# A change to a kernel

A Trainium2 kernel in raw Bass. Each change is traced through the code before it is run; then its result is given, and at the end why.

## The inputs

From the reference program:

~~~python
kernel_name = 'mk_hybrid_d1_jaxref_r8_4f498b'
~~~

The reference program's inputs, by name, type and shape:

~~~text
L0_attn_a_residual: float32 [2, 1024, 128]
L0_attn_a_w_fc: float32 [128, 128]
L0_attn_a_w_proj: float32 [128, 128]
L0_attn_a_ln_g: float32 [128]
L0_attn_a_ln_b: float32 [128]
L0_attn_b_Wq: float32 [128, 128]
L0_attn_b_bq: float32 [128]
L0_attn_b_Wk: float32 [128, 128]
L0_attn_b_bk: float32 [128]
L0_attn_b_Wv: float32 [128, 128]
L0_attn_b_bv: float32 [128]
L0_attn_b_Wbeta: float32 [128, 16]
L0_attn_b_bbeta: float32 [16]
L0_attn_b_Wo: float32 [128, 128]
L0_attn_b_bo: float32 [128]
L0_ffn_W1: float32 [8, 128, 512]
L0_ffn_b1: float32 [8, 512]
L0_ffn_W2: float32 [8, 512, 128]
L0_ffn_b2: float32 [8, 128]
~~~

## The kernel

This version passes the check below.

~~~python
from contextlib import ExitStack
import concourse.bass as bass
from concourse import mybir
ALU = mybir.AluOpType
ACT = mybir.ActivationFunctionType
F32 = mybir.dt.float32
AX_X = mybir.AxisListType.X
P = 128
C = 128
NB = 2
BLK = 8
QT_ = 4
NT = 2
NQ = NT * BLK // QT_
GB = P // NB
NE = 8
FF = 512
FC = FF // P
AH = 4
AD = C // AH
NM = 4
H = 16
D = C // H
RV = 10
R = 2 * D
PW = 3 * C + H
SEG = 16
EPS = 1e-5
TINY = 1e-18
ROUND = 2.0 ** 23
ROUND_S = 1.5 * 2.0 ** 23
Y_STAGES = ("bias2", "bias2ed", "project", "out", "outed")
def spread(own, other):
    s, other, n_other, filling = [], list(other), len(other), False
    for n, stage in enumerate(own):
        s.append(stage)
        filling = stage[0] in ("down", "mix") or filling and stage[0] not in ("weigh", "mixed")
        while n_other - len(other) < n_other * (n + 1) // len(own):
            if filling and other[0][0] in Y_STAGES:
                break
            s.append(other.pop(0))
            while other and (s[-1][0] in ("bias2", "out")
                             or s[-1][0] == "turn" and s[-1][1] in "PQ"):
                s.append(other.pop(0))
    return s + other
def attend(q):
    s = []
    for h in range(AH):
        s += [("score", q, h, m) for m in range(NM)]
        if h:
            s += [("mix", q, h - 1, i) for i in range(QT_)]
    return s + [("mix", q, AH - 1, i) for i in range(QT_)] + [("mixed", q)]
def norm(what, q):
    return [("stats", what, q), ("norm", what, q)]
def turn_x(what, q):
    return [("turn", "x", what, q)]
def route(f):
    return [("route", f), ("turn", "w", f), ("bias2", f), ("bias2ed", f)]
def experts(units, more):
    s, before = [], []
    for unit in units:
        own = [("up", *unit, n) for n in range(2 * FC)] + before
        before = [("down", *unit, n) for n in range(2 * QT_)] + [("weigh", *unit)]
        s += spread(own, more.get(unit, []))
    return s + before
def passes(*fs):
    return [(f, e) for f in fs for e in range(NE)]
def project(q):
    return [("project", q, i) for i in range(QT_)] + [("lengths", q)]
def blocks(t, half):
    s = [("block", t, j, part) for j in range(half * QT_, (half + 1) * QT_) for part in range(4)]
    return s + [("block", t, BLK, 3)] * half
def transfers(t):
    return ([("turn", "P", t, n) for n in range(2)] + [("unfold", t, n) for n in range(2)]
            + [("turn", "Q", t, n) for n in range(2)] + [("add", t)])
def chain(t):
    return [("state", t, g) for g in range(GB if t == 0 else GB - 1)]
def turn_states(t):
    return [("turn", "S", t, n) for n in range(2)] + [("carry", 0)] * (t == 0)
def read(t, half):
    return [("read", t, j) for j in range(half * QT_, (half + 1) * QT_)]
def put_out(t, half):
    return [("turn", "O", t, half), ("out", t, half), ("outed", t, half)]
def mingle(*lists):
    at = [((n + 0.5) / len(l), k, n) for k, l in enumerate(lists) for n in range(len(l))]
    return [lists[k][n] for _, k, n in sorted(at)]
def plan():
    def taken(stages, n):
        out = stages[:n]
        del stages[:n]
        return out
    def recur_in(q, a, c):
        return (norm("D", q) + taken(a, 4) + turn_x("D", q) + project(q) + mingle(taken(a, 8), taken(c, 6))
                + [("roots", q)] + mingle(taken(a, 6), taken(c, 6)) + [("keys", q)])
    s = norm("Y", 0) + norm("Z", 0) + turn_x("Z", 0) + attend(0) + norm("F", 0) + turn_x("F", 0)
    s += experts(passes(0), {(0, 0): route(0), (0, 3): norm("Y", 1), (0, 4): norm("Z", 1), (0, 5): turn_x("Z", 1)})
    m = blocks(0, 0)
    a = attend(1)
    s += recur_in(0, a, [])
    s += mingle(taken(a, 12), taken(m, 6)) + a + norm("F", 1) + turn_x("F", 1)
    more = {(1, u): taken(m, 2) for u in range(NE)}
    more[1, 0] += route(1)
    more[1, 5] += norm("Y", 2)
    more[1, 6] += norm("Z", 2)
    more[1, 7] += turn_x("Z", 2)
    s += experts(passes(1), more)
    m += blocks(0, 1)
    a = attend(2)
    s += recur_in(1, a, [])
    s += mingle(taken(a, 12), taken(m, 6)) + a + norm("F", 2) + turn_x("F", 2)
    more = {(2, u): taken(m, 2) for u in range(6)}
    more[2, 0] += route(2)
    c = chain(0)
    more[2, 5] += transfers(0) + norm("Y", 3)
    more[2, 6] = mingle(norm("Z", 3), taken(c, 9))
    more[2, 7] = turn_x("Z", 3) + taken(c, 9)
    s += experts(passes(2), more)
    m += blocks(1, 0)
    a = attend(3)
    s += recur_in(2, a, c)
    s += mingle(taken(a, 12), taken(m, 7)) + a + norm("F", 3) + turn_x("F", 3)
    more = {(3, u): mingle(taken(m, 3), taken(c, 12)) for u in range(3)}
    more[3, 0] += route(3)
    more[3, 3] = turn_states(0) + read(0, 0)[:2]
    more[3, 4] = read(0, 0)[2:] + put_out(0, 0)
    more[3, 5] = norm("F", 4) + read(0, 1)[:2] + put_out(0, 1)[:0]
    more[3, 6] = turn_x("F", 4) + read(0, 1)[2:] + [("route", 4)]
    more[3, 7] = route(4)[1:] + put_out(0, 1)
    s += experts(passes(3), more)
    m += blocks(1, 1)
    c = chain(1)
    more = {(4, 0): norm("D", 3), (4, 1): turn_x("D", 3) + project(3) + [("roots", 3), ("keys", 3)]}
    for u in range(2, NE):
        more[4, u] = taken(m, 3)
    more[4, 7] += transfers(1) + norm("F", 5) + turn_x("F", 5)
    more[5, 0] = mingle(route(5), taken(c, 12))
    for u in range(1, 4):
        more[5, u] = taken(c, 17)
    more[5, 4] = turn_states(1) + read(1, 0)[:2]
    more[5, 5] = read(1, 0)[2:] + put_out(1, 0)
    more[5, 6] = norm("F", 6) + read(1, 1)[:2]
    more[5, 7] = turn_x("F", 6) + [("route", 6)] + read(1, 1)[2:]
    more[6, 0] = route(6)[1:]
    more[6, 1] = put_out(1, 1)
    more[6, 5] = norm("F", 7)
    more[6, 6] = turn_x("F", 7)
    more[6, 7] = route(7)
    s += experts(passes(4, 5, 6, 7), more)
    return s
def layer_kernel(nc, residual, w_fc, w_proj, ln_g, ln_b, Wq, bq, Wk, bk, Wv, bv, Wbeta, bbeta, Wo, bo,
                 W1, b1, W2, b2, out):
    stages = plan()
    def order(*kinds):
        return {s: n for n, s in enumerate(x for x in stages if x[0] in kinds)}
    norm_no = order("norm")
    turn_no = order("turn")
    turns = 2 + len(turn_no)
    y_no = {}
    for s in stages:
        if s[0] == "mix" and s[2] == s[3] == 0:
            y_no["mix", s[1]] = len(y_no)
        elif s[0] in ("bias2", "project", "out"):
            y_no[s] = len(y_no)
        elif s[0] == "down" and s[3] == 0:
            y_no["down", s[1], s[2]] = len(y_no)
    z_no = {s: n for n, s in enumerate(s for s in stages if s[0] == "score" or s[0] == "up" and s[3] % 2 == 0)}
    state_no, unfold_no, read_no = order("state"), order("unfold"), order("read")
    out_no = order("out")
    with ExitStack() as ctx:
        def sb(name, shape):
            return ctx.enter_context(nc.sbuf_tensor(name, [P, *shape], F32))
        def bank(name):
            return ctx.enter_context(nc.psum_tensor(name, [P, 512], F32))
        def sem(name):
            return ctx.enter_context(nc.semaphore(name))
        X = sb("X", [NB * BLK, C])
        w1 = sb("w1", [NE, FF])
        w2 = sb("w2", [NE, FC, C])
        b1_cols = sb("b1_cols", [NE * FC])
        b2_rows = sb("b2_rows", [C])
        table_k = sb("table_k", [NM, AH, P])
        table_v = sb("table_v", [NM, AD])
        gain = sb("gain", [1])
        shift = sb("shift", [1])
        w_in = sb("w_in", [PW])
        b_in = sb("b_in", [PW])
        w_out = sb("w_out", [C])
        b_out = sb("b_out", [C])
        ones = sb("ones", [P])
        ident = sb("ident", [P])
        numbers = sb("numbers", [NE])
        halves = sb("halves", [QT_])
        stat = sb("stat", [2, QT_, 6])
        mv = sb("mv", [2, QT_, 2])
        var_eps = sb("var_eps", [2, QT_])
        rstd = sb("rstd", [2, QT_])
        YN = sb("YN", [4, QT_, C])
        zT = sb("zT", [2, QT_ * P])
        dT = sb("dT", [2, QT_ * P])
        xT = sb("xT", [2, QT_ * P])
        rt = sb("rt", [8, QT_])
        hit = sb("hit", [QT_, NE])
        wt = sb("wt", [4, QT_, NE])
        wT = sb("wT", [2, QT_ * P])
        hid = sb("hid", [2, 4, 512])
        qkvb = sb("qkvb", [BLK, PW])
        nkb = sb("nkb", [BLK, C])
        beta = sb("beta", [QT_, H])
        kn = sb("kn", [3, QT_, H])
        M = sb("M", [R, H, D])
        tmp = sb("tmp", [R, H, D])
        by_q = sb("by_q", [R, H, D])
        dl = sb("dl", [R, H])
        res = sb("res", [NB, BLK, R, H])
        pT = sb("pT", [D, P])
        qT = sb("qT", [D, P])
        first = sb("first", [NB, D])
        unfolded = sb("unfolded", [2, H, D, NB, SEG])
        ST = sb("ST", [D, P])
        S = sb("S", [D, H, D])
        O = sb("O", [BLK, H, D])
        early = M[:, :, :, :].rearrange("p r h e -> p (r h e)")
        wfc, wproj, b1_rows = (early[:, i * C:(i + 1) * C] for i in range(3))
        wfc4 = early[:, 3 * C:(3 + NM) * C].rearrange("p (m h d) -> p m h d", m=NM, h=AH)
        oT = pT
        TB = [bank(f"TB{i}") for i in range(2)]
        ZB = [bank(f"ZB{i}") for i in range(2)]
        YB = [bank(f"YB{i}") for i in range(2)]
        CB = ctx.enter_context(nc.psum_tensor("CB", [P, NB, GB, D], F32))
        x_in = [sem(f"x_in{q}") for q in range(NQ)]
        consts_in = sem("consts_in")
        w_in_in = sem("w_in_in")
        ff_in = sem("ff_in")
        pool_consts = sem("pool_consts")
        ident_ready = sem("ident_ready")
        var_ready = sem("var_ready")
        eps_added = sem("eps_added")
        rstd_ready = sem("rstd_ready")
        norm_ready = sem("norm_ready")
        wfc4_ready = sem("wfc4_ready")
        turn_full = sem("turn_full")
        turn_used = sem("turn_used")
        z_full = sem("z_full")
        z_used = sem("z_used")
        squared = sem("squared")
        y_full = sem("y_full")
        y_used = sem("y_used")
        route_ready = sem("route_ready")
        keys_ready = sem("keys_ready")
        length2_ready = sem("length2_ready")
        roots_ready = sem("roots_ready")
        m_ready = sem("m_ready")
        m_ready_pool = sem("m_ready_pool")
        dl_ready = sem("dl_ready")
        outer_ready = sem("outer_ready")
        by_q_ready = sem("by_q_ready")
        res_ready = sem("res_ready")
        unfold_zeroed = sem("unfold_zeroed")
        unfold_in = [sem(f"unfold_in{i}") for i in range(2)]
        state_full = sem("state_full")
        state_ready = sem("state_ready")
        o_ready = sem("o_ready")
        stored = sem("stored")
        dve_done = sem("dve_done")
        N_SMALL = 7
        def quad(t, q):
            return t[:, q * QT_:(q + 1) * QT_, :]
        def flat(ap):
            return ap.rearrange("p a b -> p (a b)")
        def x_dram(a, q, b):
            t, half = divmod(q, 2)
            return a[b].rearrange("(t g j) c -> t g j c", t=NT, j=BLK)[t, :, half * QT_:(half + 1) * QT_, :]
        def x_rows(q, b):
            return X[b * GB:(b + 1) * GB, q * QT_:(q + 1) * QT_, :]
        def turned(s):
            return 2 + turn_no[s] + 1
        def updates(t, j):
            return t * (BLK - 1) + j
        block = ctx.enter_context(nc.Block())
        @block.sync
        def _(sp):
            for b in range(NB):
                sp.dma_start(x_rows(0, b), x_dram(residual, 0, b)).then_inc(x_in[0], 16)
            sp.dma_start(wfc, w_fc).then_inc(consts_in, 16)
            sp.dma_start(wproj, w_proj).then_inc(consts_in, 16)
            sp.dma_start(gain[:, :], ln_g.rearrange("(c o) -> c o", o=1)).then_inc(consts_in, 16)
            sp.dma_start(shift[:, :], ln_b.rearrange("(c o) -> c o", o=1)).then_inc(consts_in, 16)
            sp.dma_start(b1_rows[0:NE * FC, :], b1.rearrange("e (c p) -> (e c) p", p=P)).then_inc(consts_in, 16)
            sp.dma_start(b2_rows[0:NE, :], b2).then_inc(consts_in, 16)
            sp.dma_start(b_out[0:1, :], bo.rearrange("(o c) -> o c", o=1)).then_inc(consts_in, 16)
            for q in range(1, NQ):
                for b in range(NB):
                    sp.dma_start(x_rows(q, b), x_dram(residual, q, b)).then_inc(x_in[q], 16)
            for e in range(NE):
                sp.dma_start(w1[:, e, :], W1[e]).then_inc(ff_in, 16)
                sp.dma_start(w2[:, e, :, :], W2[e].rearrange("(c p) d -> p c d", p=P)).then_inc(ff_in, 16)
            at = 0
            for w, bias in ((Wq, bq), (Wk, bk), (Wv, bv), (Wbeta, bbeta)):
                n = w.shape[1]
                sp.dma_start(w_in[:, at:at + n], w).then_inc(w_in_in, 16)
                sp.dma_start(b_in[:, at:at + n],
                             bias.rearrange("(o c) -> o c", o=1).broadcast_to([P, n])).then_inc(w_in_in, 16)
                at += n
            sp.dma_start(w_out[:, :], Wo).then_inc(w_in_in, 16)
            def unfold(t, seg):
                n = t * (GB // SEG) + seg
                if n >= 2:
                    was, part = divmod(n - 2, GB // SEG)
                    last = min((part + 1) * SEG, GB if was == 0 else GB - 1) - 1
                    sp.wait_ge(state_full, state_no["state", was, last] + 1)
                sp.wait_ge(turn_used, turned(("turn", "P", t, 1)))
                for h in range(H):
                    sp.dma_start(unfolded[h * D:(h + 1) * D, n % 2, h, :, :, :],
                                 pT[h:P:H, :, :].rearrange("x e (b g) -> x e b g", b=NB)
                                 [:, :, :, seg * SEG:(seg + 1) * SEG]).then_inc(unfold_in[n % 2], 16)
            sp.wait_ge(unfold_zeroed, 1)
            for s in stages:
                if s[0] == "unfold":
                    unfold(s[1], s[2])
                elif s[0] == "state" and s[2] in (SEG, 2 * SEG):
                    unfold(s[1], s[2] // SEG + 1)
            for q in range(NQ):
                sp.wait_ge(y_used, y_no["down", NQ + q, NE - 1] + 1)
                for b in range(NB):
                    sp.dma_start(x_dram(out, q, b), x_rows(q, b)).then_inc(stored, 16)
            sp.wait_ge(stored, 16 * NQ * NB)
        @block.gpsimd
        def _(pool):
            pool.memset(ident[:, :], 1.0).then_inc(pool_consts, 1)
            pool.wait_ge(pool_consts, 1)
            pool.affine_select(out=ident[:, :], in_=ident[:, :], compare_op=ALU.is_equal, fill=0.0, base=0,
                               pattern=[[-1, P]], channel_multiplier=1).then_inc(ident_ready, 1)
            pool.memset(halves[:, :], -0.5).then_inc(pool_consts, 1)
            pool.wait_ge(pool_consts, 2)
            pool.memset(table_k[:, :, :, :], 0.0)
            pool.memset(ones[:, :], 1.0)
            pool.iota(numbers[:, :], pattern=[[1, NE]], base=0, channel_multiplier=0,
                      allow_small_or_imprecise_dtypes=True)
            pool.memset(ST[:, :, 0:P:GB], 0.0).then_inc(pool_consts, 1)
            unfold_set = False
            for s in stages:
                if s[0] == "stats":
                    n = norm_no["norm", s[1], s[2]]
                    pool.wait_ge(var_ready, n + 1)
                    pool.tensor_scalar(var_eps[:, n % 2, :], mv[:, n % 2, :, 1], EPS, 1.0, ALU.add,
                                       ALU.mult).then_inc(eps_added, 1)
                    pool.wait_ge(eps_added, n + 1)
                    pool.tensor_tensor(rstd[:, n % 2, :], var_eps[:, n % 2, :], halves[:, 0:QT_],
                                       ALU.pow).then_inc(rstd_ready, 1)
                elif s[0] == "block" and s[2] < BLK and s[3] >= 2:
                    b, j, part = s[1:]
                    n = b * BLK + j
                    if part == 2 and j:
                        pool.wait_ge(dl_ready, updates(b, j))
                        pool.tensor_tensor(tmp[:, RV:R, :, :],
                                           dl[:, RV:R, :].rearrange("p r (h o) -> p r h o", o=1)
                                           .to_broadcast([P, R - RV, H, D]),
                                           nkb[:, j, :].rearrange("p (o h e) -> p o h e", o=1, h=H)
                                           .to_broadcast([P, R - RV, H, D]), ALU.mult).then_inc(outer_ready, 1)
                    elif part == 3:
                        if j:
                            pool.wait_ge(by_q_ready, n)
                            pool.wait_ge(outer_ready, updates(b, j))
                            pool.tensor_tensor(M[:, RV:R, :, :], M[:, RV:R, :, :], tmp[:, RV:R, :, :],
                                               ALU.add).then_inc(m_ready_pool, 1)
                            pool.wait_ge(m_ready_pool, updates(b, j))
                        pool.wait_ge(m_ready, n + 1)
                        if n:
                            pool.wait_ge(res_ready, n)
                        pool.tensor_tensor(by_q[:, :, :, :].rearrange("p r h e -> p r (h e)"),
                                           M[:, :, :, :].rearrange("p r h e -> p r (h e)"),
                                           qkvb[:, j, 0:C].rearrange("p (o c) -> p o c", o=1)
                                           .to_broadcast([P, R, C]), ALU.mult).then_inc(by_q_ready, 1)
                if not unfold_set and s[0] == "up":
                    unfold_set = True
                    pool.memset(unfolded[:, :, :, :, :, :], 0.0).then_inc(unfold_zeroed, 1)
        @block.tensor
        def _(pe):
            fills = [0]
            def turn(parts, n):
                bank_ = TB[n % 2]
                if n >= 2:
                    pe.wait_ge(turn_used, n - 1)
                for at, ap, rows, cols in parts:
                    last = pe.transpose(bank_[0:rows, at:at + cols], ap, ident[0:cols, 0:cols])
                last.then_inc(turn_full, 1)
            def y_bank(key):
                n = y_no[key]
                if n >= 2:
                    pe.wait_ge(y_used, n - 1)
                return YB[n % 2]
            pe.wait_ge(ident_ready, 1)
            pe.wait_ge(consts_in, 16 * N_SMALL)
            pe.wait_ge(wfc4_ready, 1)
            turn([(m * P, flat(wfc4[:, m, :, :]), P, P) for m in range(NM)], 0)
            turn([(0, wproj, P, P), (P, b1_rows[0:NE * FC, :], P, NE * FC)], 1)
            pe.wait_ge(pool_consts, 3)
            unfolds = 0
            for s in stages:
                kind = s[0]
                if kind == "turn":
                    n = 2 + turn_no[s]
                    what = s[1]
                    if what == "x":
                        k = norm_no["norm", s[2], s[3]]
                        pe.wait_ge(norm_ready, k + 1)
                        turn([(i * P, YN[:, k % 4, i, :], P, P) for i in range(QT_)], n)
                    elif what == "w":
                        pe.wait_ge(route_ready, s[2] + 1)
                        turn([(i * P, wt[:, s[2] % 4, i, :], NE, P) for i in range(QT_)], n)
                    elif what == "P":
                        pe.wait_ge(m_ready, BLK * (s[2] + 1))
                        pe.wait_ge(m_ready_pool, updates(s[2], BLK - 1))
                        turn([(i * P, flat(M[:, D:R, :, 4 * s[3] + i]), P, P) for i in range(4)], n)
                    elif what == "Q":
                        pe.wait_ge(m_ready, BLK * (s[2] + 1))
                        pe.wait_ge(m_ready_pool, updates(s[2], BLK - 1))
                        turn([(i * P, flat(M[:, 4 * s[3] + i, :, :]), P, P) for i in range(4)], n)
                    elif what == "S":
                        pe.wait_ge(state_ready, GB if s[2] == 0 else 2 * GB)
                        turn([(i * P, ST[:, 4 * s[3] + i, :], P, P) for i in range(4)], n)
                    elif what == "O":
                        pe.wait_ge(o_ready, read_no["read", s[2], 4 * s[3] + 3] + 1)
                        turn([(i * P, O[:, 4 * s[3] + i, :, :].rearrange("p h d -> p (h d)"), P, P)
                              for i in range(4)], n)
                elif kind == "score":
                    q, h, m = s[1:]
                    if h == m == 0:
                        pe.wait_ge(turn_used, turned(("turn", "x", "Z", q)))
                    z = z_no[s]
                    if z >= 2:
                        pe.wait_ge(z_used, z - 1)
                    pe.matmul(ZB[z % 2][:, :], table_k[:, m, h, :], zT[:, q % 2, :], start=True,
                              stop=True).then_inc(z_full, 1)
                elif kind == "mix":
                    q, h, i = s[1:]
                    k = q * AH + h
                    if h == i == 0:
                        y_bank(("mix", q))
                    yb = YB[y_no["mix", q] % 2]
                    if i == 0:
                        pe.wait_ge(squared, NM * (k + 1))
                    for m in range(NM):
                        last = pe.matmul(yb[:, i * C + h * AD:i * C + (h + 1) * AD],
                                         hid[:, k % 2, m, i * P:(i + 1) * P], table_v[:, m, :],
                                         start=(m == 0), stop=(m == NM - 1))
                    if h == AH - 1 and i == QT_ - 1:
                        last.then_inc(y_full, 1)
                elif kind == "bias2":
                    f = s[1]
                    pe.wait_ge(turn_used, turned(("turn", "w", f)))
                    yb = y_bank(s)
                    for i in range(QT_):
                        last = pe.matmul(yb[:, i * C:(i + 1) * C], wT[0:NE, f % 2, i * P:(i + 1) * P],
                                         b2_rows[0:NE, :], start=True, stop=True)
                    last.then_inc(y_full, 1)
                elif kind == "up":
                    f, e, n = s[1:]
                    c, half = divmod(n, 2)
                    if e == 0 and n == 0:
                        pe.wait_ge(ff_in, 16 * 2 * NE)
                        pe.wait_ge(turn_used, turned(("turn", "x", "F", f)))
                    z = z_no["up", f, e, 2 * c]
                    if z >= 2 and not half:
                        pe.wait_ge(z_used, z - 1)
                    cols = slice(half * 2 * P, (half + 1) * 2 * P)
                    last = pe.matmul(ZB[z % 2][:, cols], w1[:, e, c * P:(c + 1) * P], xT[:, f % 2, cols],
                                     start=True, stop=True)
                    if half:
                        last.then_inc(z_full, 1)
                elif kind == "down":
                    f, e, n = s[1:]
                    i, half = divmod(n, 2)
                    u = f * NE + e
                    if n == 0:
                        y_bank(("down", f, e))
                        pe.wait_ge(z_used, z_no["up", f, e, 2 * FC - 2] + 1)
                    yb = YB[y_no["down", f, e] % 2]
                    for c in range(half * FC // 2, (half + 1) * FC // 2):
                        last = pe.matmul(yb[:, i * C:(i + 1) * C], hid[:, u % 2, c, i * P:(i + 1) * P],
                                         w2[:, e, c, :], start=(c == 0), stop=(c == FC - 1))
                    if n == 2 * QT_ - 1:
                        last.then_inc(y_full, 1)
                elif kind == "project":
                    q, i = s[1:]
                    if i == 0:
                        pe.wait_ge(w_in_in, 16 * 9)
                        pe.wait_ge(turn_used, turned(("turn", "x", "D", q)))
                    pe.matmul(y_bank(s)[:, 0:PW], dT[:, q % 2, i * P:(i + 1) * P], w_in[:, :], start=True,
                              stop=True).then_inc(y_full, 1)
                elif kind == "add":
                    t = s[1]
                    pe.wait_ge(turn_used, turned(("turn", "Q", t, 1)))
                    if t:
                        pe.wait_ge(state_ready, GB)
                    for b in range(NB):
                        pe.matmul(CB[:, b, :, :], ident[:, :],
                                  qT[:, :, b * GB:(b + 1) * GB].rearrange("p d g -> p g d"),
                                  start=True, stop=True)
                elif kind == "state":
                    t, g = s[1:]
                    n = t * (GB // SEG) + g // SEG
                    if g % SEG == 0:
                        pe.wait_ge(unfold_in[n % 2], 16 * H * (n // 2 + 1))
                    if t or g:
                        pe.wait_ge(state_ready, t * (GB + 1) + g)
                    for b in range(NB):
                        last = pe.matmul(CB[:, b, g, :],
                                         unfolded[:, n % 2, :, :, b, g % SEG].rearrange("p h e -> p (h e)"),
                                         ST[:, :, b * GB + g], start=False, stop=True, skip_group_check=True)
                    last.then_inc(state_full, 1)
                elif kind == "out":
                    b, n = s[1:]
                    pe.wait_ge(turn_used, turned(("turn", "O", b, n)))
                    yb = y_bank(s)
                    for i in range(QT_):
                        pe.matmul(yb[:, i * C:(i + 1) * C], ones[0:1, :], b_out[0:1, :], start=True, stop=False)
                        last = pe.matmul(yb[:, i * C:(i + 1) * C], oT[:, n * QT_ + i, :], w_out[:, :],
                                         start=False, stop=True)
                    last.then_inc(y_full, 1)
        @block.scalar
        def _(act):
            act.wait_ge(pool_consts, 3)
            act.wait_ge(turn_full, 1)
            for h in range(AH):
                rows = slice(h * AD, (h + 1) * AD)
                last = act.activation(table_k[rows, :, h, :], TB[0][rows, :].rearrange("p (m c) -> p m c", m=NM),
                                      ACT.Copy)
            last.then_inc(turn_used, 1)
            act.wait_ge(turn_full, 2)
            act.activation(table_v[:, :, :], TB[1][:, 0:C].rearrange("p (m d) -> p m d", m=NM), ACT.Copy)
            act.activation(b1_cols[:, :], TB[1][:, P:P + NE * FC], ACT.Copy).then_inc(turn_used, 1)
            for s in stages:
                kind = s[0]
                if kind == "turn":
                    n = 2 + turn_no[s]
                    act.wait_ge(turn_full, n + 1)
                    tb = TB[n % 2]
                    four = tb[:, :].rearrange("p (i t) -> p i t", i=4)
                    what = s[1]
                    if what == "x" and s[2] == "Z":
                        act.wait_ge(consts_in, 16 * N_SMALL)
                        ins = act.activation(zT[:, s[3] % 2, :], tb[:, :], ACT.Identity, bias=shift[:, 0:1],
                                             scale=gain[:, 0:1])
                    elif what == "x" and s[2] == "F":
                        ins = act.activation(xT[:, s[3] % 2, :], tb[:, :], ACT.Copy)
                    elif what == "x":
                        ins = act.activation(dT[:, s[3] % 2, :], tb[:, :], ACT.Copy)
                    elif what == "w":
                        ins = act.activation(wT[0:NE, s[2] % 2, :], tb[0:NE, :], ACT.Copy)
                    elif what == "P":
                        ins = act.activation(pT[:, 4 * s[3]:4 * s[3] + 4, :], four, ACT.Copy)
                    elif what == "Q":
                        ins = act.activation(qT[:, 4 * s[3]:4 * s[3] + 4, :], four, ACT.Copy)
                    elif what == "S":
                        ins = act.activation(S[:, 4 * s[3]:4 * s[3] + 4, :, :],
                                             tb[:, :].rearrange("p (d h e) -> p d h e", d=4, h=H), ACT.Copy)
                    elif what == "O":
                        ins = act.activation(oT[:, 4 * s[3]:4 * s[3] + 4, :], four, ACT.Copy)
                    ins.then_inc(turn_used, 1)
                elif kind == "score":
                    q, h, m = s[1:]
                    k = q * AH + h
                    z = z_no[s]
                    act.wait_ge(z_full, z + 1)
                    act.activation(hid[:, k % 2, m, :], ZB[z % 2][:, :], ACT.Relu).then_inc(z_used, 1)
                    for n in range(max(m - 1, 0), m + (m == NM - 1)):
                        act.wait_ge(z_used, z + 1 + n - m)
                        act.activation(hid[:, k % 2, n, :], hid[:, k % 2, n, :], ACT.Square).then_inc(squared, 1)
                elif kind == "up" and s[3] % 2:
                    f, e, c = s[1], s[2], s[3] // 2
                    u = f * NE + e
                    z = z_no["up", f, e, 2 * c]
                    act.wait_ge(z_full, z + 1)
                    n = e * FC + c
                    act.activation(hid[:, u % 2, c, :], ZB[z % 2][:, :], ACT.Relu,
                                   bias=b1_cols[:, n:n + 1]).then_inc(z_used, 1)
                elif kind == "roots":
                    q = s[1]
                    if q:
                        act.wait_ge(keys_ready, q)
                    act.wait_ge(length2_ready, q + 1)
                    act.activation(beta[:, :, :], qkvb[:, (q % 2) * QT_:(q % 2 + 1) * QT_, 3 * C:PW], ACT.Sigmoid)
                    act.activation(kn[:, 1, :, :], kn[:, 0, :, :], ACT.Sqrt).then_inc(roots_ready, 1)
                elif kind == "state":
                    t, g = s[1:]
                    act.wait_ge(state_full, state_no[s] + 1)
                    to = ST[:, :, g + 1:P:GB].rearrange("p d b -> p b d") if g < GB - 1 else first[:, :, :]
                    act.activation(to, CB[:, :, g, :], ACT.Copy).then_inc(state_ready, 1)
                elif kind == "carry":
                    act.wait_ge(turn_full, 2 + turn_no["turn", "S", 0, 1] + 1)
                    act.wait_ge(state_ready, GB)
                    act.activation(ST[:, :, 0:P:GB].rearrange("p d b -> p b d"), first[:, :, :], ACT.Copy)\
                       .then_inc(state_ready, 1)
        @block.vector
        def _(dve):
            links = [0]
            def link(ins):
                links[0] += 1
                ins.then_inc(dve_done, 1)
                dve.wait_ge(dve_done, links[0])
            dve.wait_ge(consts_in, 16 * N_SMALL)
            for m in range(NM):
                last = dve.tensor_copy(wfc4[:, m, :, :], wfc[:, m * AD:(m + 1) * AD]
                                       .rearrange("p (o d) -> p o d", o=1).to_broadcast([P, AH, AD]))
            last.then_inc(wfc4_ready, 1)
            dve.wait_ge(pool_consts, 3)
            for s in stages:
                kind = s[0]
                if kind == "stats":
                    what, q = s[1:]
                    n = norm_no["norm", what, q]
                    if what == "Y":
                        dve.wait_ge(x_in[q], 16 * NB)
                    src = YN[:, norm_no["norm", "Y", q] % 4, :, :] if what == "Z" else quad(X, q % NQ)
                    for i in range(QT_):
                        last = dve.bn_stats(stat[:, n % 2, i, :], src[:, i, :])
                    link(last)
                    for i in range(QT_):
                        last = dve.bn_aggr(mv[:, n % 2, i, :], stat[:, n % 2, i, :])
                    last.then_inc(var_ready, 1)
                elif kind == "norm":
                    what, q = s[1:]
                    n = norm_no[s]
                    src = YN[:, norm_no["norm", "Y", q] % 4, :, :] if what == "Z" else quad(X, q % NQ)
                    dve.wait_ge(rstd_ready, n + 1)
                    old = [t for t in turn_no if t[1] == "x" and norm_no["norm", t[2], t[3]] == n - 4]
                    if old:
                        dve.wait_ge(turn_full, 2 + turn_no[old[0]] + 1)
                    for i in range(QT_):
                        last = dve.tensor_scalar(YN[:, n % 4, i, :], src[:, i, :], mv[:, n % 2, i, 0:1],
                                                 rstd[:, n % 2, i:i + 1], ALU.subtract, ALU.mult)
                    last.then_inc(norm_ready, 1)
                    dve.wait_ge(norm_ready, n + 1)
                    if what == "Y":
                        link(dve.tensor_tensor(flat(quad(X, q)), flat(quad(X, q)), flat(YN[:, n % 4, :, :]),
                                               ALU.add))
                elif kind in ("mixed", "bias2ed", "outed"):
                    if kind == "mixed":
                        y, q = y_no["mix", s[1]], s[1]
                    elif kind == "bias2ed":
                        y, q = y_no["bias2", s[1]], s[1] % NQ
                    else:
                        y, q = y_no["out", s[1], s[2]], 2 * s[1] + s[2]
                    dve.wait_ge(y_full, y + 1)
                    link_to = dve.tensor_tensor(flat(quad(X, q)), flat(quad(X, q)), YB[y % 2][:, :], ALU.add)
                    link_to.then_inc(y_used, 1)
                    dve.wait_ge(y_used, y + 1)
                elif kind == "route":
                    f = s[1]
                    y = YN[:, norm_no["norm", "F", f] % 4, :, :]
                    sm, ab, rd, up_, fl, ng, t8, hh = (rt[:, i, :] for i in range(8))
                    link(dve.tensor_tensor(sm, y[:, :, 0], y[:, :, 1], ALU.add))
                    link(dve.scalar_tensor_tensor(out=ab, in0=sm, scalar=-1.0, in1=sm, op0=ALU.mult, op1=ALU.max))
                    link(dve.tensor_scalar(rd, ab, ROUND, None, ALU.add))
                    link(dve.tensor_scalar(rd, rd, ROUND, None, ALU.subtract))
                    link(dve.tensor_tensor(up_, rd, ab, ALU.is_gt))
                    link(dve.tensor_tensor(fl, rd, up_, ALU.subtract))
                    link(dve.tensor_scalar(ng, sm, 0.0, -2.0, ALU.is_lt, ALU.mult))
                    link(dve.scalar_tensor_tensor(out=hh, in0=ng, scalar=1.0, in1=fl, op0=ALU.add, op1=ALU.mult))
                    link(dve.tensor_scalar(t8, hh, 1.0 / NE, None, ALU.mult))
                    link(dve.tensor_scalar(rd, t8, ROUND_S, None, ALU.add))
                    link(dve.tensor_scalar(rd, rd, ROUND_S, None, ALU.subtract))
                    link(dve.tensor_tensor(up_, rd, t8, ALU.is_gt))
                    link(dve.tensor_tensor(fl, rd, up_, ALU.subtract))
                    link(dve.scalar_tensor_tensor(out=hh, in0=fl, scalar=-float(NE), in1=hh, op0=ALU.mult,
                                                  op1=ALU.add))
                    link(dve.tensor_tensor(hit[:, :, :],
                                           hh.rearrange("p (i o) -> p i o", o=1).to_broadcast([P, QT_, NE]),
                                           numbers[:, :].rearrange("p (o e) -> p o e", o=1)
                                           .to_broadcast([P, QT_, NE]), ALU.is_equal))
                    w = wt[:, f % 4, :, :]
                    link(dve.tensor_scalar(hit[:, :, :], hit[:, :, :], 0.5, None, ALU.mult))
                    if f >= 4:
                        dve.wait_ge(turn_full, 2 + turn_no["turn", "w", f - 4] + 1)
                    dve.tensor_tensor(w[:, :, 1:NE], hit[:, :, 1:NE], hit[:, :, 0:NE - 1], ALU.add)
                    dve.tensor_tensor(w[:, :, 0:1], hit[:, :, 0:1], hit[:, :, NE - 1:NE], ALU.add)\
                       .then_inc(route_ready, 1)
                    dve.wait_ge(route_ready, f + 1)
                elif kind == "weigh":
                    f, e = s[1:]
                    y = y_no["down", f, e]
                    dve.wait_ge(y_full, y + 1)
                    for i in range(QT_):
                        xq = X[:, (f % NQ) * QT_ + i, :]
                        last = dve.scalar_tensor_tensor(out=xq, in0=YB[y % 2][:, i * C:(i + 1) * C],
                                                        scalar=wt[:, f % 4, i, e:e + 1], in1=xq, op0=ALU.mult,
                                                        op1=ALU.add)
                    last.then_inc(y_used, 1)
                    dve.wait_ge(y_used, y + 1)
                elif kind == "project":
                    q, i = s[1:]
                    y = y_no[s]
                    dve.wait_ge(y_full, y + 1)
                    dve.tensor_tensor(qkvb[:, (q % 2) * QT_ + i, :], YB[y % 2][:, 0:PW], b_in[:, :], ALU.add)\
                       .then_inc(y_used, 1)
                    dve.wait_ge(y_used, y + 1)
                elif kind == "lengths":
                    q = s[1]
                    js = slice((q % 2) * QT_, (q % 2 + 1) * QT_)
                    k3 = qkvb[:, js, C:2 * C]
                    t4 = tmp[:, 0:QT_, :, :].rearrange("p a b e -> p (a b e)")
                    link(dve.tensor_tensor(t4.rearrange("p (j c) -> p j c", j=QT_), k3, k3, ALU.mult))
                    dve.tensor_reduce(flat(kn[:, 0, :, :]), t4.rearrange("p (a e) -> p a e", e=D), AX_X, ALU.add)\
                       .then_inc(length2_ready, 1)
                    dve.wait_ge(length2_ready, q + 1)
                elif kind == "keys":
                    q = s[1]
                    js = slice((q % 2) * QT_, (q % 2 + 1) * QT_)
                    k4 = qkvb[:, js, C:2 * C].rearrange("p j (h e) -> p j h e", h=H)
                    dve.wait_ge(roots_ready, q + 1)
                    link(dve.tensor_scalar(kn[:, 1, :, :], kn[:, 1, :, :], TINY, None, ALU.max))
                    link(dve.reciprocal(kn[:, 2, :, :], kn[:, 1, :, :]))
                    link(dve.tensor_tensor(kn[:, 2, :, :], kn[:, 2, :, :], kn[:, 0, :, :], ALU.mult))
                    link(dve.tensor_tensor(kn[:, 2, :, :], kn[:, 2, :, :], kn[:, 1, :, :], ALU.add))
                    link(dve.tensor_scalar(kn[:, 2, :, :], kn[:, 2, :, :], 0.5, 1e-6, ALU.mult, ALU.add))
                    link(dve.reciprocal(kn[:, 2, :, :], kn[:, 2, :, :]))
                    def over_row(a):
                        return a.rearrange("p j (h o) -> p j h o", o=1).to_broadcast([P, QT_, H, D])
                    link(dve.tensor_tensor(k4, k4, over_row(kn[:, 2, :, :]), ALU.mult))
                    link(dve.tensor_scalar(kn[:, 0, :, :], beta[:, :, :], -1.0, None, ALU.mult))
                    dve.tensor_tensor(nkb[:, js, :].rearrange("p j (h e) -> p j h e", h=H), k4,
                                      over_row(kn[:, 0, :, :]), ALU.mult).then_inc(keys_ready, 1)
                    dve.wait_ge(keys_ready, q + 1)
                elif kind == "block":
                    b, j, part = s[1:]
                    m3 = M[:, :, :, :].rearrange("p r h e -> p r (h e)")
                    t3 = tmp[:, :, :, :].rearrange("p r h e -> p r (h e)")
                    if part == 0:
                        if j == 0:
                            link(dve.tensor_copy(dl[:, D:R, :],
                                                 qkvb[:, j, C:2 * C].rearrange("p (h d) -> p d h", h=H)))
                        else:
                            if j > 1:
                                dve.wait_ge(m_ready_pool, updates(b, j - 1))
                            k_j = qkvb[:, j, C:2 * C].rearrange("p (o c) -> p o c", o=1).to_broadcast([P, R, C])
                            link(dve.tensor_tensor(t3, m3, k_j, ALU.mult))
                    elif part == 1:
                        v_j = qkvb[:, j, 2 * C:3 * C].rearrange("p (h d) -> p d h", h=H)
                        if j == 0:
                            link(dve.tensor_scalar(dl[:, 0:D, :], v_j, -1.0, None, ALU.mult))
                        else:
                            link(dve.tensor_reduce(flat(dl[:, :, :]),
                                                   tmp[:, :, :, :].rearrange("p r h e -> p (r h) e"), AX_X, ALU.add))
                            dve.tensor_tensor(dl[:, 0:D, :], dl[:, 0:D, :], v_j, ALU.subtract)\
                               .then_inc(dl_ready, 1)
                            dve.wait_ge(dl_ready, updates(b, j))
                    elif part == 2:
                        if j == 0 and b:
                            dve.wait_ge(turn_full, 2 + turn_no["turn", "Q", b - 1, 1] + 1)
                        to, rows = (M, R) if j == 0 else (tmp, RV)
                        link(dve.tensor_tensor(to[:, 0:rows, :, :],
                                               dl[:, 0:rows, :].rearrange("p r (h o) -> p r h o", o=1)
                                               .to_broadcast([P, rows, H, D]),
                                               nkb[:, j, :].rearrange("p (o h e) -> p o h e", o=1, h=H)
                                               .to_broadcast([P, rows, H, D]), ALU.mult))
                    else:
                        n = b * BLK + j
                        if j:
                            dve.wait_ge(by_q_ready, n)
                            dve.tensor_reduce(flat(res[:, b, j - 1, :, :]),
                                              by_q[:, :, :, :].rearrange("p r h e -> p (r h) e"), AX_X,
                                              ALU.add).then_inc(res_ready, 1)
                            dve.wait_ge(res_ready, n)
                        if j == 0:
                            rows = M[:, D:R, :, :].rearrange("p r h e -> p (r h e)")
                            for e in range(D):
                                diag = rows[:, e * C + e:(e + 1) * C:D]
                                last = dve.tensor_scalar(diag, diag, 1.0, None, ALU.add)
                        elif j < BLK:
                            last = dve.tensor_tensor(m3[:, 0:RV, :], m3[:, 0:RV, :], t3[:, 0:RV, :], ALU.add)
                        if j < BLK:
                            last.then_inc(m_ready, 1)
                            dve.wait_ge(m_ready, n + 1)
                elif kind == "read":
                    b, j = s[1:]
                    if j == 0:
                        dve.wait_ge(turn_used, turned(("turn", "S", b, 1)))
                        if b:
                            dve.wait_ge(turn_full, 2 + turn_no["turn", "O", b - 1, 1] + 1)
                    t4 = tmp[:, 0:D, :, :]
                    back = res[:, b, j, D:R, :].rearrange("p e (o h) -> p o h e", o=1).to_broadcast([P, D, H, D])
                    o_j = O[:, j, :, :].rearrange("p h d -> p d h")
                    link(dve.tensor_tensor(t4, S[:, :, :, :], back, ALU.mult))
                    link(dve.tensor_reduce(o_j, t4, AX_X, ALU.add))
                    dve.tensor_tensor(o_j, o_j, res[:, b, j, 0:D, :], ALU.add).then_inc(o_ready, 1)
                    dve.wait_ge(o_ready, read_no[s] + 1)
_INS = ["L0_attn_a_residual", "L0_attn_a_w_fc", "L0_attn_a_w_proj", "L0_attn_a_ln_g", "L0_attn_a_ln_b",
        "L0_attn_b_Wq", "L0_attn_b_bq", "L0_attn_b_Wk", "L0_attn_b_bk", "L0_attn_b_Wv", "L0_attn_b_bv",
        "L0_attn_b_Wbeta", "L0_attn_b_bbeta", "L0_attn_b_Wo", "L0_attn_b_bo",
        "L0_ffn_W1", "L0_ffn_b1", "L0_ffn_W2", "L0_ffn_b2"]
def kernel(**inputs):
    import numpy as _np
    import concourse.bacc as _bacc
    from concourse import mybir as _mybir
    from concourse.bass_utils import run_bass_kernel_spmd as _run
    nc = _bacc.Bacc("TRN2", target_bir_lowering=False, num_devices=1)
    arrays, args = {}, []
    for name in _INS:
        a = _np.ascontiguousarray(inputs[name])
        arrays[f"in_{name}"] = a
        args.append(nc.dram_tensor(f"in_{name}", a.shape, _mybir.dt.from_np(a.dtype), kind="ExternalInput").ap())
    shape = inputs["L0_attn_a_residual"].shape
    args.append(nc.dram_tensor("out_0", shape, _mybir.dt.float32, kind="ExternalOutput").ap())
    layer_kernel(nc, *args)
    r = _run(nc, [arrays], core_ids=[0])
    return r.results[0]["out_0"]
~~~

## The check

Each version is built for the chip and then run in the instruction-level simulator with its race detector on. The run must end, and the outputs must be finite and agree with the reference within bounds. A version can fail by a data race, a semaphore race, a deadlock, NaN or inf, wrong values, a read of memory that it has not written, or a refusal by the build. The simulator fills memory that was never written with NaN and refuses most reads of bytes that still belong to an earlier tile.

## Change 1, to the kernel above

~~~diff
--- before.py
+++ after.py
@@ -56,12 +56,12 @@
     return [("turn", "x", what, q)]
 def route(f):
     return [("route", f), ("turn", "w", f), ("bias2", f), ("bias2ed", f)]
-def experts(units, more):
+def experts(units, more, after={}):
     s, before = [], []
     for unit in units:
         own = [("up", *unit, n) for n in range(2 * FC)] + before
         before = [("down", *unit, n) for n in range(2 * QT_)] + [("weigh", *unit)]
-        s += spread(own, more.get(unit, []))
+        s += spread(own, more.get(unit, [])) + after.get(unit, [])
     return s + before
 def passes(*fs):
     return [(f, e) for f in fs for e in range(NE)]
@@ -111,41 +111,44 @@
     more = {(2, u): taken(m, 2) for u in range(6)}
     more[2, 0] += route(2)
     c = chain(0)
-    more[2, 5] += transfers(0) + norm("Y", 3)
-    more[2, 6] = mingle(norm("Z", 3), taken(c, 9))
+    more[2, 5] = mingle(more[2, 5], norm("Y", 3))
+    more[2, 6] = transfers(0) + norm("Z", 3)
     more[2, 7] = turn_x("Z", 3) + taken(c, 9)
     s += experts(passes(2), more)
     m += blocks(1, 0)
     a = attend(3)
     s += recur_in(2, a, c)
-    s += mingle(taken(a, 12), taken(m, 7)) + a + norm("F", 3) + turn_x("F", 3)
-    more = {(3, u): mingle(taken(m, 3), taken(c, 12)) for u in range(3)}
+    s += mingle(taken(a, 12), taken(m, 7), taken(c, 4)) + a + norm("F", 3) + turn_x("F", 3)
+    more = {(3, u): mingle(taken(m, 3), taken(c, 13 if u else 1)) for u in range(4)}
     more[3, 0] += route(3)
-    more[3, 3] = turn_states(0) + read(0, 0)[:2]
-    more[3, 4] = read(0, 0)[2:] + put_out(0, 0)
-    more[3, 5] = norm("F", 4) + read(0, 1)[:2] + put_out(0, 1)[:0]
-    more[3, 6] = turn_x("F", 4) + read(0, 1)[2:] + [("route", 4)]
-    more[3, 7] = route(4)[1:] + put_out(0, 1)
+    more[3, 4] = turn_states(0) + read(0, 0)[:2]
+    more[3, 5] = read(0, 0)[2:] + put_out(0, 0)
+    more[3, 6] = norm("F", 4) + read(0, 1)[:3]
+    more[3, 7] = read(0, 1)[3:] + turn_x("F", 4) + [("route", 4)]
     s += experts(passes(3), more)
     m += blocks(1, 1)
     c = chain(1)
-    more = {(4, 0): norm("D", 3), (4, 1): turn_x("D", 3) + project(3) + [("roots", 3), ("keys", 3)]}
-    for u in range(2, NE):
+    s += norm("D", 3)
+    more = {}
+    after = {(4, 0): turn_x("D", 3) + project(3) + [("roots", 3)]}
+    more[4, 1] = route(4)[1:] + [("keys", 3)] + put_out(0, 1)
+    for u in range(2, 7):
         more[4, u] = taken(m, 3)
-    more[4, 7] += transfers(1) + norm("F", 5) + turn_x("F", 5)
-    more[5, 0] = mingle(route(5), taken(c, 12))
-    for u in range(1, 4):
-        more[5, u] = taken(c, 17)
-    more[5, 4] = turn_states(1) + read(1, 0)[:2]
-    more[5, 5] = read(1, 0)[2:] + put_out(1, 0)
-    more[5, 6] = norm("F", 6) + read(1, 1)[:2]
-    more[5, 7] = turn_x("F", 6) + [("route", 6)] + read(1, 1)[2:]
-    more[6, 0] = route(6)[1:]
+    last = m.pop()
+    after[4, 6] = m + transfers(1)
+    more[4, 7] = norm("F", 5) + [last] + turn_x("F", 5)
+    more[5, 0] = mingle(taken(c, 10), route(5))
+    for u in range(1, 6):
+        more[5, u] = taken(c, 12)
+    more[5, 5] = c + turn_states(1) + read(1, 0)[:2]
+    more[5, 6] = read(1, 0)[2:] + put_out(1, 0)
+    more[5, 7] = norm("F", 6) + read(1, 1)[:1] + turn_x("F", 6) + [("route", 6)]
+    more[6, 0] = route(6)[1:] + read(1, 1)[1:]
     more[6, 1] = put_out(1, 1)
     more[6, 5] = norm("F", 7)
     more[6, 6] = turn_x("F", 7)
     more[6, 7] = route(7)
-    s += experts(passes(4, 5, 6, 7), more)
+    s += experts(passes(4, 5, 6, 7), more, after)
     return s
 def layer_kernel(nc, residual, w_fc, w_proj, ln_g, ln_b, Wq, bq, Wk, bk, Wv, bv, Wbeta, bbeta, Wo, bo,
                  W1, b1, W2, b2, out):
@@ -257,6 +260,7 @@
         res_ready = sem("res_ready")
         unfold_zeroed = sem("unfold_zeroed")
         unfold_in = [sem(f"unfold_in{i}") for i in range(2)]
+        unfold_in_pool = [sem(f"unfold_in_pool{i}") for i in range(2)]
         state_full = sem("state_full")
         state_ready = sem("state_ready")
         o_ready = sem("o_ready")
@@ -276,6 +280,17 @@
             return 2 + turn_no[s] + 1
         def updates(t, j):
             return t * (BLK - 1) + j
+        def unfold(engine, done, t, seg, heads):
+            n = t * (GB // SEG) + seg
+            if n >= 2:
+                was, part = divmod(n - 2, GB // SEG)
+                last = min((part + 1) * SEG, GB if was == 0 else GB - 1) - 1
+                engine.wait_ge(state_full, state_no["state", was, last] + 1)
+            engine.wait_ge(turn_used, turned(("turn", "P", t, 1)))
+            for h in heads:
+                engine.dma_start(unfolded[h * D:(h + 1) * D, n % 2, h, :, :, :],
+                                 pT[h:P:H, :, :].rearrange("x e (b g) -> x e b g", b=NB)
+                                 [:, :, :, seg * SEG:(seg + 1) * SEG]).then_inc(done[n % 2], 16)
         block = ctx.enter_context(nc.Block())
         @block.sync
         def _(sp):
@@ -302,23 +317,12 @@
                              bias.rearrange("(o c) -> o c", o=1).broadcast_to([P, n])).then_inc(w_in_in, 16)
                 at += n
             sp.dma_start(w_out[:, :], Wo).then_inc(w_in_in, 16)
-            def unfold(t, seg):
-                n = t * (GB // SEG) + seg
-                if n >= 2:
-                    was, part = divmod(n - 2, GB // SEG)
-                    last = min((part + 1) * SEG, GB if was == 0 else GB - 1) - 1
-                    sp.wait_ge(state_full, state_no["state", was, last] + 1)
-                sp.wait_ge(turn_used, turned(("turn", "P", t, 1)))
-                for h in range(H):
-                    sp.dma_start(unfolded[h * D:(h + 1) * D, n % 2, h, :, :, :],
-                                 pT[h:P:H, :, :].rearrange("x e (b g) -> x e b g", b=NB)
-                                 [:, :, :, seg * SEG:(seg + 1) * SEG]).then_inc(unfold_in[n % 2], 16)
             sp.wait_ge(unfold_zeroed, 1)
             for s in stages:
                 if s[0] == "unfold":
-                    unfold(s[1], s[2])
+                    unfold(sp, unfold_in, s[1], s[2], range(0, H, 2))
                 elif s[0] == "state" and s[2] in (SEG, 2 * SEG):
-                    unfold(s[1], s[2] // SEG + 1)
+                    unfold(sp, unfold_in, s[1], s[2] // SEG + 1, range(0, H, 2))
             for q in range(NQ):
                 sp.wait_ge(y_used, y_no["down", NQ + q, NE - 1] + 1)
                 for b in range(NB):
@@ -371,6 +375,10 @@
                                            M[:, :, :, :].rearrange("p r h e -> p r (h e)"),
                                            qkvb[:, j, 0:C].rearrange("p (o c) -> p o c", o=1)
                                            .to_broadcast([P, R, C]), ALU.mult).then_inc(by_q_ready, 1)
+                elif s[0] == "unfold":
+                    unfold(pool, unfold_in_pool, s[1], s[2], range(1, H, 2))
+                elif s[0] == "state" and s[2] in (SEG, 2 * SEG):
+                    unfold(pool, unfold_in_pool, s[1], s[2] // SEG + 1, range(1, H, 2))
                 if not unfold_set and s[0] == "up":
                     unfold_set = True
                     pool.memset(unfolded[:, :, :, :, :, :], 0.0).then_inc(unfold_zeroed, 1)
@@ -501,7 +509,8 @@
                     t, g = s[1:]
                     n = t * (GB // SEG) + g // SEG
                     if g % SEG == 0:
-                        pe.wait_ge(unfold_in[n % 2], 16 * H * (n // 2 + 1))
+                        pe.wait_ge(unfold_in[n % 2], 16 * H // 2 * (n // 2 + 1))
+                        pe.wait_ge(unfold_in_pool[n % 2], 16 * H // 2 * (n // 2 + 1))
                     if t or g:
                         pe.wait_ge(state_ready, t * (GB + 1) + g)
                     for b in range(NB):
~~~

### Trace

1. The hunks, in order.
   - `experts` gains `after`, appended behind a unit's spread list.
   - `plan`, pass 2: `norm("Y", 3)` moves into a mingle, and `transfers(0)` moves to (2,6).
   - `plan`, pass 3: `chain(0)` is dealt out differently, and the reads and `put_out` move one unit later.
   - `plan`, passes 4 to 6: `norm("D", 3)`, project 3, `route(4)[1:]`, `put_out(0, 1)`, the end of `blocks(1, 1)`, `transfers(1)`, part of `chain(1)` and the reads of t=1 move.
   - New semaphores `unfold_in_pool[0..1]`.
   - `unfold` becomes a shared function. SP issues even heads and GpSimd issues odd heads into `unfolded` from `pT`.
   - GpSimd gains two branches that call it.
   - TensorE waits on both semaphore pairs, `16 * H // 2` per use.

2. `after`: a unit's own list is 8 ups, then the previous unit's 8 downs and its weigh. Appended stages therefore come after a closed down group. `after[4, 0]` holds `project(3)`; unit (4,0) starts with `before=[]`, so no down bank is open. The y numbering follows the stage list on both TensorE and VectorE, so this closes.

3. Pass 2. `m` holds 17 stages after `blocks(0, 1)`. Six go to the attend mingle and ten to units 0 to 4, leaving `block(0,8,3)` for unit 5. `transfers(0)` in unit 6 comes after every `m_ready` and `m_ready_pool` increment of t=0, and its wait for `m_ready` 8 can be met.

4. Does pass 3 place all of `chain(0)`? It has 64 states. Nine go to (2,7), 12 to the two mingles of `recur_in`, 4 beside attend 3, 1 to (3,0), then 13, 13 and the last 12. The sum is 9+12+4+1+38 = 64. `turn_states(0)` follows at (3,4), and its wait for `state_ready` 64 is met. `blocks(1, 0)` has 16 stages: 7, 3, 3, 3, 0. They end before the reads at (3,4), so `tmp` is not shared between a half-done block and a read.

5. Norm numbering at the end: Y3=11, Z3=12, D2=13, F3=14, F4=15, D3=16, F5=17, F6=18, F7=19. D3 reuses the YN slot of 12 and waits for Z3's turn, which is earlier in the list. F6 waits for F3's turn, also earlier. Each stats is followed by its own norm, so `stat[n % 2]` and `mv[n % 2]` stay paired.

6. Unit (4,1) has seven extra stages over 17 own stages. `bias2` falls at n=4, and `bias2ed` follows at once. `keys` and the O turn fall inside the downs, and `out` is held back by `filling` until the weigh. The y groups do not cross. `last = m.pop()`: 17−15 leaves `block(1,7,3)` and `block(1,8,3)`. The first precedes `transfers(1)`, which gives `m_ready` 16 and `m_ready_pool` 14. The second only reduces `by_q` into `res` and leaves M alone.

7. Could GpSimd's DMA writes to `unfolded` race with its own `memset(unfolded)`? GpSimd waits on no `unfold_zeroed`. Behind the memset come later var_eps instructions, each followed by `pool.wait_ge(eps_added, n + 1)`, and several such waits lie before the first unfold. The ordering rests on each core finishing its share of the memset before its share of the later instruction; the Trainium skill's GPSIMD page says a core starts the next instruction after its share of the last, and an instruction completes when all eight cores are done. The chain closes it.

8. Semaphore counts of the split. Eight DMAs of 16 give 128 per use on each of `unfold_in[n % 2]` and `unfold_in_pool[n % 2]`, and `16 * H // 2` is 128. For n=2 the issuer first waits for `state_full` of state (0,15), which TensorE reaches only after both n=0 waits. No two uses of one semaphore are in flight together. GpSimd's waits name only earlier stages, so its in-order queue adds no cycle. For `pT`, the alias `oT` is rewritten by O turns only after the chain of that t has waited for all of its unfolds, provided the whole chain is in the list.

9. Is all of `chain(1)` in the list? `GB` is 128/2 = 64, so `chain(1)` has 63 states, g=0..62. `more[5, 0] = mingle(taken(c, 10), route(5))` takes g=0..9. The loop `for u in range(1, 6): more[5, u] = taken(c, 12)` runs u=1: g=10..21; u=2: 22..33; u=3: 34..45; u=4: 46..57; u=5: the remaining five, 58..62. `taken` deletes them from `c`, which is now empty.

10. The next line is `more[5, 5] = c + turn_states(1) + read(1, 0)[:2]`. It assigns rather than adds, and `c` is `[]`. The five stages stored by u=5 are overwritten. Does any other line emit g=58..62? None does; `c` is not read again and `experts` reads only `more` and `after`.

11. Does the missing tail stop the build by a lookup? `unfold` for t=1 looks up `state_no` for (0,47), (0,63), (1,15) and (1,31), all present. State (1,62) is never looked up, so instruction generation goes through.

12. Who waits on those states? For the S turn of t=1, TensorE runs `pe.wait_ge(state_ready, GB if s[2] == 0 else 2 * GB)`, which is 128. The increments are 64 from t=0, 1 from `carry`, and 58 from t=1 (g=0..57), or 123 in all. ScalarE is the only writer of `state_ready`. At the S turn ScalarE waits for `turn_full`, which TensorE has not given, and VectorE's `read(1,0)` waits for `turn_used` of that turn. TensorE never passes the wait. SP then waits for the `y_used` of the last downs for ever.

13. Weighing: the split of the unfolds, the `pT` alias and the moved norms close on the printed waits. The overwritten `more[5, 5]` is certain on every schedule: `state_ready` ends at 123 against a wait for 128. The run is expected to stop in pass 5 with TensorE waiting at the first S turn of t=1, before any output is stored.

Verdict before the run: it deadlocks (chance of passing: 3 in 100).

### Result

The version deadlocked.

~~~text
DeadlockException: Deadlock detected!
simulate(): machine quiescent with 21 timeline(s) still parked — deadlock:
  core 0 I-175: parked on SemWait { wait: SyncWait { sync_type: semaphore, id: 120, ant_name: Some("y_used"), wait_mode: sem_ge_imm, wait_value: Some(78), wait_reg: None }, receive_overhead_ns: 0 }
  core 0 I-2938: parked on SemWait { wait: SyncWait { sync_type: semaphore, id: 137, ant_name: Some("state_ready"), wait_mode: sem_ge_imm, wait_value: Some(128), wait_reg: None }, receive_overhead_ns: 12 }
  core 0 I-4563: parked on SemWait { wait: SyncWait { sync_type: semaphore, id: 114, ant_name: Some("turn_full"), wait_mode: sem_ge_imm, wait_value: Some(35), wait_reg: None }, receive_overhead_ns: 8 }
[cut]
~~~

## Trying a fix

Steps 9 to 12 found it: `state_ready` 128 is the S turn's wait, short at 123, and `turn_full` 35 is ScalarE awaiting that turn. `y_used` 78 is SP's wait for quarter 1, so quarter 0 was already issued, contrary to step 13. The loop must leave five states.

~~~diff
--- before.py
+++ after.py
@@ -139,5 +139,5 @@
     more[4, 7] = norm("F", 5) + [last] + turn_x("F", 5)
     more[5, 0] = mingle(taken(c, 10), route(5))
-    for u in range(1, 6):
+    for u in range(1, 5):
         more[5, u] = taken(c, 12)
     more[5, 5] = c + turn_states(1) + read(1, 0)[:2]
~~~

Units 1 to 4 now take g=10 to 57, and `c` still holds g=58 to 62 for unit 5, ahead of `turn_states(1)`. Then 64+1+63 gives 128. No later unfold is added, since g=48 opens the last segment. The risk lies in what never ran: the reads, `put_out(1, 0)` and passes 6 and 7. Their waits name earlier stages, and `out` is held until the weigh, so a pass is likely. Chance of passing: 91 in 100.

The patched version passed the check.

The run confirms the count: every wait now ends, and the reads and `put_out` of t = 1 that had never run agree with the reference; the patched version was not run on a chip. The patch cures the fault, since the five lost states are computed before the S turn. It gives up nothing of the change, and the only waits it adds are those of the five states.

## Why change 1 failed

The rule comes from the code: a wait must not exceed the increments that the program issues. Before the change the loop filled units 1 to 3 of pass 5 with all that was left, 12 + 3 * 17 = 63 states, and the next assignment used the free key `more[5, 4]`. On a chip the same wait could not be met either: the Trainium skill's page on debugging hangs lists unsatisfiable semaphore waits as a cause (not run).

The trace in hindsight. The verdict before the run was right. Steps 9, 10 and 12 decided it.

Three statements are false. Step 1, "the reads and `put_out` move one unit later": `read(0, 1)[2]` stays in unit (3,6), and `put_out(0, 1)` goes two units on, from (3,7) to (4,1). Step 12, "SP then waits for the `y_used` of the last downs": the printed 78 is the group of `("down", 5, 7)`, since 4 mixes, 16 projects, 7 `bias2`, 3 `out` and 48 downs make 78. Step 13, "before any output is stored": SP had passed its q = 0 wait, and that quarter's stores were issued.

The patched version keeps the split unfolds and the moved norms, so the check accepts them together; the memset order of step 7 was not run on a chip.

To carry over. When a change redistributes a list of stages over dictionary entries, count the stages that reach the final list and look for a later assignment to a key the loop has already filled. Compare the resulting increments with every constant wait, here `2 * GB`.
